# A change to a kernel

A Trainium2 kernel in raw Bass. Each change is traced through the code before it is run; then its result is given, and at the end why.

## The inputs

The reference program's inputs, by name, type and shape:

~~~text
x: float32 [8, 512, 512]
ctx_2048: float32 [8, 512, 1024]
itok_Bx1_68_817: int32 [8, 1]
mask_BxS2_ik0: int32 [8, 512]
g_xattn: float32 [2]
g_ffn: float32 [2]
L0_xattn_b: float32 [512]
L0_ffn_weight: float32 [512, 512]
L0_ffn_aux_weight1: float32 [512, 512]
L0_ffn_aux_weight2: float32 [512, 512]
L0_ffn_bias: float32 [512]
L1_xattn_b: float32 [1]
L1_ffn_w_gate: float32 [1536, 512]
L1_ffn_w_up: float32 [1536, 512]
L1_ffn_w_down: float32 [512, 1536]
~~~

## The kernel

This version passes the check below. Parts that the changes do not touch are left out, as marked.

~~~python
from contextlib import ExitStack
import concourse.bass as bass
import numpy as np
from concourse import mybir
F32 = mybir.dt.float32
F32R = mybir.dt.float32r
BF16 = mybir.dt.bfloat16
F16 = mybir.dt.float16
I32 = mybir.dt.int32
I16 = mybir.dt.int16
U16 = mybir.dt.uint16
ALU = mybir.AluOpType
ACT = mybir.ActivationFunctionType
AX = mybir.AxisListType
RMAX = bass.bass_isa.ReduceOp.max
P = 128
B, S, D = 8, 512, 512
T = S // P
C = D // P
# ... lines 20 to 35 stand in the diff
class Held:
    def __init__(self, sem):
        self.act, self.dve, self.pool, self.sp = (sem("held_" + e) for e in ("act", "dve", "pool", "sp"))
def bank_of(what):
    if what[0].endswith("_turn") and what[0] != "f_turn":
        return "ad"[what[2] % 2]
    if what[0] == "f_turn":
        return "a"
    return "d" if what[0] == "f_mm" and what[2] == 1 else None
def holds(what):
# ... lines 46 to 81 stand in the diff
        assert len(used) == len(set(used)), jobs
# ... lines 83 to 101 stand in the diff
        self.bi = None if pair is None else 2 * pair + par
        self.next_par = 0 if pair is None else 1 - par
        self.next_b = 0 if pair is None else (2 * pair + 1 if par == 0 else (2 * pair + 2) % B)
    def count(self, numbers, what, each=1, more=0):
        pre, per = numbers
        if self.bi is None:
            return OFF + each * pre[what] + more
        return self.bi * (each * len(per)) + each * (len(pre) + per[what]) + more + OFF
    def unit(self, u):
# ... lines 111 to 116 stand in the diff
    w_in = [sb(f"w_in{k}", [P, C, D], F32) for k in range(4)]
    w_leftT = sb("w_leftT", [P, C, P], F32)
    loaded = sem("w_loaded")
    turned = sem("w_turned")
    done = sem("w_done")
    moved = sem("w_moved")
    def pe_program(pe):
        pe.wait_ge(loaded, 16 * 4)
        for n in range(2 * C):
# ... lines 126 to 151 left out
def phase1(nc, sb, sem, held, dram, gates, banks, ident, w_ffn):
    iota = sb("iota", [P, S], F32)
    half = sb("half", [P, 1], F32)
    b0_row = sb("b0_row", [P, S], F32)
    b1_col = sb("b1_col", [P, 1], F32)
    ffn_bias = sb("ffn_bias", [P, D], F32)
    seq_i = sb("seq_i", [P, B], I32)
    seq_f = sb("seq_f", [P, B], F32)
    nbias = sb("nbias", [P, 2, 2, S], F32)
    x = sb("x", [P, 2, T, D], F32)
    kv = sb("kv", [P, 2, 2 * D], F32)
    kT = sb("kT", [P, 2, H0, S], F32R)
    v = sb("v", [P, 2, T, 3, D], BF16)
    v_rest = sb("v_rest", [P, D], F32)
    qT = [sb("q0T", [P, 2, H0, P], F32R), sb("q1T", [P, 2, H0, P], F32R)]
    parts = {j: sb("parts_" + j, [P, H0, 3, DH0], F32R) for j in ("q", "k")}
# ... lines 168 to 179 stand in the diff
    o_sb = [sb("o_sb0", [P, D], F32), sb("o_sb1", [P, D], F32)]
    ymax = sb("ymax", [P, T], F32)
    yall = dram["yall"]
    s_bank, pT_bank, o_bank, misc = banks[0:2], banks[2:4], banks[4:6], {"a": banks[6], "d": banks[7]}
    consts_in = sem("consts_in")
    gates_ready = sem("gates_ready")
    seq_ready = sem("seq_ready")
    x_in = [sem("x_in0"), sem("x_in1")]
    kv_in = [sem("kv_in0"), sem("kv_in1")]
    mask_in = sem("mask_in")
    x_store, y_store = sem("x_store"), sem("y_store")
# ... lines 191 to 193 left out
    exp_done = sem("exp_done")
    pT_ready = sem("pT_ready")
    hi_done = sem("hi_done")
    lo_done = sem("lo_done")
    pv_done = sem("pv_done")
    filled = {"a": sem("a_filled"), "d": sem("d_filled")}
    freed = {"a": sem("a_freed"), "d": sem("d_freed")}
    stats = {j: sem("stats_" + j) for j in NORMS}
    rs_step = {j: sem("rs_step_" + j) for j in NORMS}
    normed = {j: sem("normed_" + j) for j in NORMS}
    hi_part = {j: sem("hi_part_" + j) for j in parts}
    lo_part = {j: sem("lo_part_" + j) for j in parts}
    v_step = sem("v_step")
    end_step = [sem("end_step0"), sem("end_step1")]
    x_step = [sem("x_step0"), sem("x_step1")]
    f_tanh = sem("f_tanh")
    f_step = sem("f_step")
    y_max = sem("y_max")
# ... lines 212 to 214 left out
    def x_tile(place, j, t):
        if j == "q":
            layer, t = t
            par, t = (place.par, t) if layer else tile_of_q0(place, t)
        else:
            par = place.par
        return x[:, par, t, :]
    def emptied(what, place):
        if what[0] == "f_turn":
            return xnT[:, :, :].rearrange("p c i -> p (c i)"), misc["a"][:, :]
        kind, a, g = what
        bank = misc[bank_of(what)][0:ST, :].rearrange("p (k i) -> p k i", k=4)
        if kind == "k_turn":
            return kT[0:ST, place.next_par, 4 * g:4 * g + 4, P * a:P * a + P], bank
        layer, t = a
        t = t if layer else tile_of_q0(place, t)[1]
        return qT[layer][0:ST, t % 2, 4 * g:4 * g + 4, :], bank
    def wait_turned(eng, place, j, what):
        jobs = PROLOGUE if place.bi is None else JOBS
        turns = [w for w in jobs if w[0] == j + "_turn"]
        before = [w for w in turns if jobs.index(w) < jobs.index(what)]
        if not before and place.bi is None:
            return
        for k in "ad":
            w = [w for w in (before or turns) if bank_of(w) == k][-1]
            n = place.count(BANK_NO[k], w, 1, 1)
            eng.wait_ge(filled[k], n if before else n - len(BANK_NO[k][1]))
    def pe_job(pe, place, what):
        kind, k = what[0], bank_of(what)
        if kind in ("q_turn", "k_turn"):
            j, g = kind[0], what[2]
            if g == 0:
                no, w = (KV_NO, ("kv_split", what[1])) if j == "k" else (NORM_NO[j], ("norm", j, what[1]))
                pe.wait_ge(hi_part[j], place.count(no, w, 1, 1))
                pe.wait_ge(lo_part[j], place.count(no, w, 1, 1))
            pe.wait_ge(freed[k], place.count(BANK_NO[k], what))
            for n in range(4):
                h = 4 * g + n
                src = parts[j][:, h, :, :].bitcast(F32).rearrange("p a d -> p (a d)")
                last = nc.tensor.transpose(misc[k][0:ST, P * n:P * n + P], src, ident[:, :])
            last.then_inc(filled[k], 1)
        elif kind == "f_turn":
            pe.wait_ge(normed["f"], place.count(NORM_NO["f"], ("norm", "f", what[1]), 1, 1))
            pe.wait_ge(freed["a"], place.count(BANK_NO["a"], what))
            for c in range(C):
                last = nc.tensor.transpose(misc["a"][:, P * c:P * c + P], xn["f"][:, P * c:P * c + P], ident[:, :])
            last.then_inc(filled["a"], 1)
        elif kind == "f_mm":
            if what[2] == 0:
                pe.wait_ge(freed["a"], place.count(BANK_NO["a"], ("f_turn", what[1]), 1, 1))
                pe.wait_ge(freed["d"], place.count(BANK_NO["d"], ("f_mm", what[1], 1)))
            for c in range(2 * what[2], 2 * what[2] + 2):
                last = nc.tensor.matmul(misc["d"][:, :], xnT[:, c, :], w_ffn[:, c, :], start=(c == 0), stop=(c == C - 1))
            if what[2] == 1:
                last.then_inc(filled["d"], 1)
    def pe_scores(pe, place, u):
        _, layer, t, h = UNITS[u]
        if h == 0:
            job = t if layer else t - 1
            for k, g in (("a", G - 2), ("d", G - 1)):
                if job >= 0:
                    pe.wait_ge(freed[k], place.count(BANK_NO[k], ("q_turn", (layer, job), g), 1, 1))
                else:
                    pe.wait_ge(freed[k], place.bi * len(BANK_NO[k][1]) + (len(BANK_NO[k][0]) + OFF))
            if u == 0:
                pe.wait_ge(v_step, place.bi * (4 * T) + (4 * T + OFF))
        pe.wait_ge(exp_done, place.unit(u - 2))
        stacks = [2 * h, 2 * h + 1] if layer else [h]
        for n, k in enumerate(stacks):
            last = nc.tensor.matmul(s_bank[u % 2][:, :], qT[layer][0:ST, t % 2, k, :],
                                    kT[0:ST, place.par, k, :], start=(n == 0), stop=(n == len(stacks) - 1))
        last.then_inc(s_ready, 1)
    def pe_turn(pe, place, u):
        pe.wait_ge(exp_done, place.unit(u))
        pe.wait_ge(lo_done, place.unit(u - 2))
        for c in range(T):
            last = nc.tensor.transpose(pT_bank[u % 2][:, P * c:P * c + P], p[:, u % 2, P * c:P * c + P], ident[:, :])
        last.then_inc(pT_ready, 1)
    def pe_values(pe, place, u):
        k, layer, t, h = UNITS[u]
        dh = DH1 if layer else DH0
        if h == 0:
            was = SEGMENTS[k - 2]
            pe.wait_ge(end_step[was[0]], place.nth(3 * T, 3 * was[1] + 3 - (3 * T if k < 2 else 0)))
# ... lines 299 to 305 stand in the diff
    def pe_program(pe):
        for s in (s_ready, pT_ready, pv_done, *filled.values()):
            pe.sem_inc(s, OFF)
# ... lines 309 to 333 stand in the diff
            wait_turned(act, place, "k", what)
            split_high("k", kv[:, kc % 2, 0:D])
        elif bank_of(what) == "a":
            act.wait_ge(filled["a"], place.count(BANK_NO["a"], what, 1, 1))
            if kind == "f_turn":
                act.wait_ge(filled["d"], place.count(BANK_NO["d"], ("f_mm", what[1], 1)))
            out, bank = emptied(what, place)
            nc.scalar.activation(out, bank, ACT.Copy).then_inc(freed["a"], 1)
        elif kind == "f_out":
            act.wait_ge(freed["d"], place.count(BANK_NO["d"], ("f_mm", what[1], 1), 1, 1))
            nc.scalar.activation(f_out[:, :], f_out[:, :], ACT.Tanh).then_inc(f_tanh, 1)
    def high_and_low(j):
        if j == "k":
            return parts[j][:, :, 0:2, :], parts[j][:, :, 2, :]
        return parts[j][:, :, 0:3:2, :], parts[j][:, :, 1, :]
    def split_high(j, src):
        src = src.rearrange("p (h d) -> p h d", h=H0).unsqueeze(2).broadcast_to([P, H0, 2, DH0])
        nc.scalar.activation(high_and_low(j)[0], src, ACT.Copy).then_inc(hi_part[j], 1)
    def kv_loaded(place, kc):
        n = kc // 2 + 1
        return 16 * n if place.bi is None else place.bi * 32 + 16 * (2 + n)
    def act_exp(act, place, u):
        _, layer, t, h = UNITS[u]
        act.wait_ge(max_ready, place.unit(u))
        act.wait_ge(pT_ready, place.unit(u - 2))
        if h == 0:
            act.wait_ge(end_step[layer], place.nth(3 * T, 3 * t - 3))
        nc.scalar.activation(p[:, u % 2, :], s_bank[u % 2][:, :], ACT.Exp, bias=nmax[:, u % 4:u % 4 + 1], scale=-1.0,
# ... lines 362 to 386 stand in the diff
        dve.wait_ge(exp_done, place.unit(u - 4))
        dve.sem_inc(held.dve, 1)
        out = s_bank[u % 2][:, :]
        nc.vector.tensor_tensor_reduce(out, out, nbias[:, place.par, layer, :], 1.0, BIG, ALU.add, ALU.min,
# ... lines 391 to 398 stand in the diff
        if kind == "norm":
            j, t = what[1:]
            if j == "q" and t == (0, T - 1):
                par = place.next_par
                if place.bi is None:
                    dve.wait_ge(x_in[0], 16)
                else:
                    dve.wait_ge(x_in[par], place.pair * 16 + (16 if par else 32))
            elif j == "f":
                dve.wait_ge(x_step[0], place.nth(T, t + 1))
            elif j == "q" and t[0] == 1:
                dve.wait_ge(f_step, place.nth(2 * T, 2 * t[1] + 2))
            elif j == "y":
# ... lines 412 to 418 stand in the diff
            dve.wait_ge(filled["d"], place.count(BANK_NO["d"], what, 1, 1))
            out, bank = emptied(what, place)
            nc.vector.tensor_copy(out, bank).then_inc(freed["d"], 1)
        elif kind in ("end0", "end1"):
            layer, t = int(kind[3]), what[1]
            dh, heads = (DH1, H1) if layer else (DH0, H0)
            k, u = SEGMENTS.index((layer, t)), END[layer, t] - 1
            dve.wait_ge(exp_done, place.unit(u))
            nc.vector.reciprocal(rinv[layer][:, :], rsum[layer][:, t % 2, :]).then_inc(end_step[layer], 1)
            dve.wait_ge(end_step[layer], place.nth(3 * T, 3 * t + 1))
            nc.vector.tensor_scalar(rinv[layer][:, :], rinv[layer][:, :], gates[:, layer:layer + 1], None,
                                    ALU.mult).then_inc(end_step[layer], 1)
            dve.wait_ge(end_step[layer], place.nth(3 * T, 3 * t + 2))
            dve.wait_ge(pv_done, place.unit(u))
            dve.wait_ge(x_step[layer], place.nth(T, t))
            nc.vector.tensor_tensor(o_sb[layer][:, :].rearrange("p (h d) -> p h d", h=heads),
                                    o_bank[k % 2][:, :].rearrange("p (h d) -> p h d", h=heads),
                                    rinv[layer][:, :].unsqueeze(2).broadcast_to([P, heads, dh]),
                                    ALU.mult).then_inc(end_step[layer], 1)
        elif kind == "f_mm" and what[2] == 1:
            dve.wait_ge(filled["d"], place.count(BANK_NO["d"], what, 1, 1))
            dve.wait_ge(f_step, place.nth(2 * T, 2 * what[1]))
            nc.vector.tensor_tensor(f_out[:, :], misc["d"][:, :], ffn_bias[:, :], ALU.add).then_inc(freed["d"], 1)
        elif kind == "y_out":
            t = what[1]
            dve.wait_ge(normed["y"], place.count(NORM_NO["y"], ("norm", "y", t), 1, 1))
            nc.vector.tensor_reduce(yall[:, bass.ds(place.bi * T + t, 1)], xn["y"][:, :], AX.X, ALU.max,
                                    apply_absolute_value=True).then_inc(y_max, 1)
        elif kind == "bias":
            par = place.next_par
            col = seq_f[:, 0:1] if place.bi is None else seq_f[:, bass.ds(place.next_b, 1)]
            dve.wait_ge(mask_in, 16 if place.bi is None else place.bi * 16 + 32)
            nc.vector.tensor_scalar(nbias[:, par, 0, :], iota[:, :], col, MASK0, ALU.is_ge, ALU.mult).then_inc(bias_step, 1)
            nc.vector.tensor_scalar(nbias[:, par, 1, :], mask_row(par), -MASK1, MASK1, ALU.mult, ALU.add).then_inc(bias_step, 1)
            dve.wait_ge(bias_step, place.count(BIAS_NO, what, 4, 2))
            nc.vector.tensor_tensor(nbias[:, par, 0, :], nbias[:, par, 0, :], b0_row[:, :], ALU.subtract).then_inc(bias_step, 1)
            nc.vector.tensor_scalar(nbias[:, par, 1, :], nbias[:, par, 1, :], b1_col[:, 0:1], None,
                                    ALU.subtract).then_inc(bias_step, 1)
            dve.wait_ge(bias_step, place.count(BIAS_NO, what, 4, 4))
    def dve_program(dve):
        for s in (max_ready, lo_done, freed["d"], *stats.values(), y_max, bias_step):
            dve.sem_inc(s, OFF)
        for s in end_step:
            dve.sem_inc(s, OFF)
        dve.wait_ge(consts_in, N_CONSTS)
        nc.vector.tensor_copy(seq_f[:, :], seq_i[:, :]).then_inc(seq_ready, 1)
        nc.vector.memset(half[:, :], -0.5).then_inc(seq_ready, 1)
        dve.wait_ge(seq_ready, 2)
# ... lines 467 to 482 stand in the diff
        nc.gpsimd.tensor_tensor(low, src.rearrange("p (h d) -> p h d", h=H0), high[:, :, 0, :].bitcast(F32),
# ... lines 484 to 516 stand in the diff
            split_low(pool, place, "k", KV_NO, what, kv[:, kc % 2, 0:D])
            vals, out = kv[:, kc % 2, D:2 * D], v[:, place.next_par, kc]
            if place.bi is not None:
                pool.wait_ge(pv_done, place.unit(-1))
            pool.sem_inc(held.pool, 1)
            nc.gpsimd.tensor_scalar(out[:, 0, :], vals, 1.0, 1.0, ALU.mult, ALU.mult).then_inc(v_step, 1)
            pool.wait_ge(v_step, place.count(KV_NO, what, 4, 1))
            nc.gpsimd.tensor_tensor(v_rest[:, :], vals, out[:, 0, :], ALU.subtract).then_inc(v_step, 1)
            pool.wait_ge(v_step, place.count(KV_NO, what, 4, 2))
            pool.sem_inc(held.pool, 1)
            nc.gpsimd.tensor_scalar(out[:, 1, :], v_rest[:, :], 1.0, 1.0, ALU.mult, ALU.mult).then_inc(v_step, 1)
            pool.wait_ge(v_step, place.count(KV_NO, what, 4, 3))
            nc.gpsimd.tensor_tensor(out[:, 2, :], v_rest[:, :], out[:, 1, :], ALU.subtract).then_inc(v_step, 1)
            pool.wait_ge(v_step, place.count(KV_NO, what, 4, 4))
        elif kind in ("end0", "end1"):
            layer, t = int(kind[3]), what[1]
            xt = x[:, place.par, t, :]
            pool.wait_ge(end_step[layer], place.nth(3 * T, 3 * t + 3))
            nc.gpsimd.tensor_tensor(xt, xt, o_sb[layer][:, :], ALU.add).then_inc(x_step[layer], 1)
        elif kind == "f_out":
            t = what[1]
            xt = x[:, place.par, t, :]
            pool.wait_ge(f_tanh, place.nth(T, t + 1))
            pool.sem_inc(held.pool, 1)
            nc.gpsimd.tensor_scalar(f_out[:, :], f_out[:, :], gates[:, 2:3], 1.0, ALU.mult, ALU.mult).then_inc(f_step, 1)
# ... lines 542 to 559 stand in the diff
        return ap.partition_broadcast(P)
    def sp_program(sp):
        sp.sem_inc(x_store, 16)
        sp.sem_inc(y_store, 16)
        sp.dma_start(iota[:, :], dram["iota"].partition_broadcast(P)).then_inc(consts_in, 16)
        sp.dma_start(b0_row[:, :], dram["L0_xattn_b"].partition_broadcast(P)).then_inc(consts_in, 16)
        sp.dma_start(b1_col[:, :], dram["L1_xattn_b"].partition_broadcast(P)).then_inc(consts_in, 16)
        sp.dma_start(ffn_bias[:, :], dram["L0_ffn_bias"].partition_broadcast(P)).then_inc(consts_in, 16)
        sp.dma_start(seq_i[:, :], dram["itok_Bx1_68_817"].rearrange("b o -> (b o)").partition_broadcast(P)).then_inc(consts_in, 16)
# ... lines 569 to 572 left out
        for kc in range(T):
            load_kv(sp, Place(), kc)
        with sp.Fori(0, B // 2) as pair:
            for par in (0, 1):
                place = Place(pair, par)
                sp.wait_ge(x_store, place.bi * (16 * T) + 16)
                sp.wait_ge(x_step[1], place.nth(T, 0))
                sp.dma_start(x[:, 1 - par, :, :], rows(dram["x"], place.next_b)).then_inc(x_in[1 - par], 16)
                sp.wait_ge(max_ready, place.unit(-1))
                sp.dma_start(mask_row(1 - par), dram["mask_BxS2_ik0"][place.next_b].partition_broadcast(P)).then_inc(mask_in, 16)
                for what in JOBS:
                    if what[0] == "kv_split":
                        load_kv(sp, place, what[1])
                    elif what[0] == "y_out":
                        t = what[1]
                        sp.wait_ge(x_step[1], place.nth(T, t + 1))
                        sp.dma_start(dram["x_mid"][place.bi * T + t], x[:, par, t, :]).then_inc(x_store, 16)
                        sp.wait_ge(normed["y"], place.count(NORM_NO["y"], ("norm", "y", t), 1, 1))
                        sp.dma_start(dram["y_mid"][place.bi * T + t], xn["y"][:, :]).then_inc(y_store, 16)
        sp.wait_ge(x_store, 16 * (B * T + 1))
        sp.wait_ge(y_store, 16 * (B * T + 1))
    def load_kv(sp, place, kc):
        if place.bi is not None or kc >= 2:
            what = ("kv_split", kc)
            sp.wait_ge(hi_part["k"], place.count(KV_NO, what, 1, -1))
            sp.sem_inc(held.sp, 1)
            sp.wait_ge(v_step, place.count(KV_NO, what, 4, -4))
        sp.dma_start(kv[:, kc % 2, :], dram["ctx_2048"][place.next_b, P * kc:P * kc + P, :]).then_inc(kv_in[kc % 2], 16)
    return pe_program, act_program, dve_program, pool_program, sp_program
I = 1536
N_BLK = B * S // 512
# ... lines 604 to 614 left out
class Turns:
    def __init__(self, nc, sb, sem, held, name, banks, ident):
# ... lines 617 to 620 left out
        self.scale = sb(name + "_scale", [P, 2, D // WBLK], F32)
# ... lines 622 to 632 left out
    def quantise_x(self, dve, n, half_n, k, x_inv):
        dve.wait_ge(self.loaded[k], 16 * half_n + 16)
        self.nc.vector.tensor_scalar(self.raw[:, k, :], self.raw[:, k, :], x_inv[:, 0:1], ROUND,
                                     ALU.mult, ALU.add).then_inc(self.quantised, 1)
    def quantise_w(self, dve, n, half_n, n4, k):
        size, scale, inv = self.size[:, k, :], self.scale[:, k, :], self.inv[:, k, :]
# ... lines 639 to 643 left out
        self.nc.vector.tensor_scalar(scale, size, 1.0 / WMAX, TINY, ALU.mult, ALU.max).then_inc(self.w_step, 1)
        dve.wait_ge(self.w_step, n4 + 2 + OFF)
        self.nc.vector.reciprocal(inv, scale).then_inc(self.w_step, 1)
        dve.wait_ge(self.w_step, n4 + 3 + OFF)
        blocks = self.raw[:, k, :].rearrange("p (b w) -> p b w", w=WBLK)
        self.nc.vector.tensor_tensor(blocks, blocks, inv.unsqueeze(2).broadcast_to([P, D // WBLK, WBLK]),
                                     ALU.mult).then_inc(self.w_step, 1)
# ... lines 651 to 653 left out
    def restore_x(self, pool, n, k):
# ... lines 655 to 657 left out
        self.nc.gpsimd.tensor_scalar(self.src[:, k, :], self.raw[:, k, :], -ROUND, 1.0, ALU.add,
                                     ALU.mult).then_inc(self.restored, 1)
    def restore_w(self, pool, n, k):
        pool.wait_ge(self.quantised, n + 1 + OFF)
        pool.wait_ge(self.turned, n - 1 + OFF)
        self.nc.gpsimd.tensor_tensor(self.src[:, k, :].rearrange("p (b w) -> p b w", w=WBLK),
                                     self.raw[:, k, :].rearrange("p (b w) -> p b w", w=WBLK),
                                     self.scale[:, k, :].unsqueeze(2).broadcast_to([P, D // WBLK, WBLK]),
                                     ALU.mult).then_inc(self.restored, 1)
# ... lines 667 to 673 left out
    def put_high(self, act, n, k, out):
        act.wait_ge(self.turned, n + 1 + OFF)
        act.sem_inc(self.held.act, 1)
        self.nc.scalar.activation(out, self.banks[k][:, :].rearrange("p (c i) -> p c i", i=P),
                                  ACT.Copy).then_inc(self.high, 1)
    def put_low(self, dve, n, k, out, high):
        dve.wait_ge(self.high, n + 1 + OFF)
        self.nc.vector.tensor_tensor(out, self.banks[k][:, :].rearrange("p (c i) -> p c i", i=P),
                                     high.bitcast(F32), ALU.subtract).then_inc(self.low, 1)
    def start(self, engines):
        for eng, s in (("dve", self.quantised), ("dve", self.w_step), ("dve", self.low), ("pool", self.restored),
                       ("pe", self.turned), ("act", self.high)):
            if eng in engines:
                engines[eng].sem_inc(s, OFF)
class Scales:
# ... lines 689 to 694 left out
    def mult(self, dve, out, a, b):
        self.then(dve, self.nc.vector.tensor_scalar(out[:, 0:1], a[:, 0:1], b if isinstance(b, float) else b[:, 0:1],
                                                    None, ALU.mult))
    def scale(self, dve, scale, size, unit, c):
# ... lines 699 to 702 left out
def quantised_products(nc, sb, sem, held, dram, banks, ident, sc, w_hl, name, acc_name, gate_q, weights, gates):
# ... lines 704 to 735 left out
    def sp_program(sp):
# ... lines 737 to 742 left out
        def block(blk, par):
            items = {s: rest for s, *rest in x_items(blk, 1 - par)}
# ... lines 745 to 759 left out
    def pe_program(pe):
# ... lines 761 to 769 left out
        def block(blk, par):
            items = {s: rest for s, *rest in x_items(blk, 1 - par)}
# ... lines 772 to 788 left out
    def act_program(act):
# ... lines 790 to 800 left out
        def block(blk, par):
            items = {s: rest for s, *rest in x_items(blk, 1 - par)}
            for s in range(PAIRS):
# ... lines 804 to 813 left out
                if up:
# ... lines 815 to 817 left out
                    nc.scalar.activation(gq, work[:, s % 2, :], ACT.Copy, scale=sc["gate_c"][:, 0:1]).then_inc(gate_done, 1)
                    act.wait_ge(gate_done, u + 1 + OFF)
                    act.sem_inc(held.act, 1)
                    nc.scalar.activation(work[:, s % 2, :], gq, ACT.Sigmoid, scale=sc["gate_scale"][:, 0:1]).then_inc(sigmoid_done, 1)
        each_block(act, block)
    def dve_program(dve):
# ... lines 824 to 843 left out
        def block(blk, par):
            items = {s: rest for s, *rest in x_items(blk, 1 - par)}
            for s in range(PAIRS):
# ... lines 847 to 855 left out
                if up:
                    dve.wait_ge(gate_done, u + 1 + OFF)
                    dve.wait_ge(sig_step, 2 * u + 2 + OFF)
                    nc.vector.tensor_tensor(work[:, s % 2, :], gate_q[:, bass.ds(u, 1), :].rearrange("p a i -> p (a i)"),
                                            work[:, s % 2, :], ALU.mult).then_inc(g2_done, 1)
# ... lines 861 to 877 left out
    def pool_program(pool):
# ... lines 879 to 890 left out
        def block(blk, par):
            items = {s: rest for s, *rest in x_items(blk, 1 - par)}
# ... lines 893 to 914 left out
def product_sizes(nc, sb, sem, held, dram, banks, ident, sc, w_hl, gate_q, gates):
# ... lines 916 to 939 left out
    def sp_program(sp):
# ... lines 941 to 945 left out
        def load(n, slot):
            sp.dma_start(up_f[:, slot, :].rearrange("p (u i) -> p u i", u=2),
                         dram["up"][bass.ds(2 * n, 2)].rearrange("u p i -> p u i")).then_inc(up_in[slot], 16)
# ... lines 949 to 963 left out
    def act_program(act):
# ... lines 965 to 970 left out
        def group(n, par, two):
# ... lines 972 to 974 left out
            nc.scalar.activation(work[:, par, :], gq(n), ACT.Sigmoid, scale=sc["gate_scale"][:, 0:1]).then_inc(sigmoid_done, 1)
            act.wait_ge(up_in[par], 16 * two + 16)
            act.wait_ge(stored[par], 16 * two + 16)
            nc.scalar.activation(up_q[:, par, :], up_f[:, par, :], ACT.Copy, scale=sc["up_c"][:, 0:1]).then_inc(up_quantised, 1)
            act.wait_ge(g2_done, n + 1 + OFF)
            act.sem_inc(held.act, 1)
            nc.scalar.activation(gq(n), work[:, par, :], ACT.Copy, scale=sc["g2_c"][:, 0:1]).then_inc(g2_quantised, 1)
        each_group(act, group)
    def dve_program(dve):
# ... lines 984 to 993 left out
        def group(n, par, two):
            dve.wait_ge(sig_step, 2 * n + 2 + OFF)
            nc.vector.tensor_tensor(work[:, par, :], gq(n), work[:, par, :], ALU.mult).then_inc(g2_done, 1)
            dve.wait_ge(g2_quantised, n + 1 + OFF)
            dve.wait_ge(up_quantised, n + 1 + OFF)
            nc.vector.tensor_tensor(up_f[:, par, :], gq(n), up_q[:, par, :], ALU.mult).then_inc(o_done, 1)
# ... lines 1000 to 1157 left out
def build(nc, dram):
    with ExitStack() as ctx:
# ... lines 1160 to 1163 left out
        sb = buffers(ctx)
# ... lines 1165 to 1169 left out
        banks = [ctx.enter_context(nc.psum_tensor(f"bank{k}", [P, 512], F32)) for k in range(8)]
# ... lines 1171 to 1212 left out
~~~

## The check

Each version is built for the chip and then run in the instruction-level simulator with its race detector on. The run must end, and the outputs must be finite and agree with the reference within bounds. A version can fail by a data race, a semaphore race, a deadlock, NaN or inf, wrong values, a read of memory that it has not written, or a refusal by the build. The simulator fills memory that was never written with NaN and refuses most reads of bytes that still belong to an earlier tile. The race detector takes semaphore waits and drains, with what follows from them, as order. Queue order serves between TensorE's matmuls and transposes, except in the row-tile case below; on another engine it does not order a compute instruction's write after an earlier compute instruction's read, whatever the distance. It also counts as data races, when nothing orders them, two engines on one PSUM bank and 32-partition quadrant, reads included; two matmuls from different row tiles of one tiling mode into one bank and quadrant; and two Pool instructions in which different Q7 cores both read or both write the same 16 partitions, the cores being counted from each operand's start partition. A wait on an engine's compute instruction covers its earlier compute instructions. Most reads of SBUF or PSUM bytes last written under another tensor's name are refused, padding included.

## Change 1, to the kernel above

~~~diff
--- before.py
+++ after.py
@@ -20,16 +20,16 @@
 H0, H1 = 16, 8
 DH0, DH1 = D // H0, D // H1
 G = H0 // 4
-OFF = 4
+OFF = 8
 EPS = 1e-5
 MASK0, MASK1 = 1e12, 1e30
 BIG = 3e38
-SEGMENTS = [(0, 0), (0, 1), (1, 0), (0, 2), (0, 3), (1, 1), (1, 2), (1, 3)]
+SEGMENTS = [(layer, t) for layer in (0, 1) for t in range(T)]
 UNITS = [(k, layer, t, h) for k, (layer, t) in enumerate(SEGMENTS) for h in range(H1 if layer else H0)]
 NU = len(UNITS)
 START = {seg: next(u for u, x in enumerate(UNITS) if x[0] == k) for k, seg in enumerate(SEGMENTS)}
 END = {seg: START[seg] + (H1 if seg[0] else H0) for seg in SEGMENTS}
-LAG_T, LAG_LO, LAG_PV = 1, 2, 3
+LAG_T, LAG_LO, LAG_PV = 2, 3, 4
 ST = 3 * DH0
 NORMS = ("q", "f", "y")
 Q_SCALE = (-DH0 ** -0.5, -DH1 ** -0.5)
@@ -46,36 +46,44 @@
     return "d" if what[0] == "f_mm" else bank_of(what)
 def schedule():
     at = {}
+    def free_from(slot, bank):
+        while any(holds(w) == bank for k in (-1, 0, 1) for w in at.get(slot + k, [])):
+            slot += 1
+        return slot
     def put(slot, *what):
         at.setdefault(slot, []).append(what)
+    def norm(slot, j, t):
+        put(slot, "norm", j, t)
+        put(slot + 1, "norm2", j, t)
+        put(slot + 3, "xn", j, t)
+    def queries(slot, t, turn):
+        norm(slot, "q", t)
+        put(slot + 4, "q_split", t)
+        for g in range(G):
+            put(free_from(turn, "ad"[g % 2]), "q_turn", t, g)
     for t in range(T):
         e = END[0, t] + LAG_PV
         put(e, "end0", t)
-        put(e + 1, "norm", "f", t)
-        put(e + 3, "f_turn", t)
-        put(e + 4, "f_mm", t, 0)
-        put(e + 5, "f_mm", t, 1)
-        put(e + 7, "f_out", t)
-        put(e + 8, "norm", "q", (1, t))
-        for g in range(G):
-            put(e + 10 + g // 2, "q_turn", (1, t), g)
+        norm(e + 2, "f", t)
+        put(e + 6, "f_turn", t)
+        put(e + 8, "f_mm", t, 0)
+        put(e + 9, "f_mm", t, 1)
+        put(e + 11, "f_out", t)
         e = END[1, t] + LAG_PV
         put(e, "end1", t)
-        put(e + 1, "norm", "y", t)
-        put(e + 2, "y_out", t)
-        s = (START[0, t + 1] if t + 1 < T else NU) - 8
-        put(s, "norm", "q", (0, t))
-        for g in range(G):
-            put(s + 3 + g // 2, "q_turn", (0, t), g)
+        norm(e + 2, "y", t)
+        put(e + 6, "y_out", t)
+    for t, slot in enumerate((2, 12, 28, NU - 10)):
+        queries(slot, (0, t), slot + 6)
+    for t in range(T):
+        slot = END[0, t] + LAG_PV + (13 if t else 17)
+        queries(slot, (1, t), max(slot + 6, END[1, t - 2] + 1 if t >= 2 else 0))
     put(30, "bias")
     for kc in range(T):
-        slot = 20 + 14 * kc
+        slot = 16 + 16 * kc
         put(slot, "kv_split", kc)
-        slot += 3
         for g in range(G):
-            slot += 1
-            while any(holds(w) == "ad"[g % 2] for w in at.get(slot, [])):
-                slot += 1
+            slot = free_from(slot + (2 if g else 6), "ad"[g % 2])
             put(slot, "k_turn", kc, g)
     for jobs in at.values():
         used = [holds(w) for w in jobs if holds(w)]
@@ -83,19 +91,22 @@
     return at
 AT = schedule()
 JOBS = [w for s in sorted(AT) for w in AT[s]]
-STEPS = max(AT) + 2
+WRAP = max(AT) + 2 - NU
+assert all(w[0] in ("end1", "y_out") or w[1] == "y" for s, jobs in AT.items() if s >= NU - 1 for w in jobs)
 PROLOGUE = [("bias",)]
 for _kc in range(T):
     PROLOGUE += [("kv_split", _kc)] + [("k_turn", _kc, g) for g in range(G)]
-PROLOGUE += [("norm", "q", (0, T - 1))] + [("q_turn", (0, T - 1), g) for g in range(G)]
+PROLOGUE += [("norm", "q", (0, T - 1)), ("norm2", "q", (0, T - 1)), ("xn", "q", (0, T - 1)), ("q_split", (0, T - 1))] + [("q_turn", (0, T - 1), g) for g in range(G)]
 def number(want):
     return tuple({w: n for n, w in enumerate(w for w in jobs if want(w))} for jobs in (PROLOGUE, JOBS))
 BANK_NO = {k: number(lambda w: bank_of(w) == k) for k in "ad"}
 NORM_NO = {j: number(lambda w: w[:2] == ("norm", j)) for j in NORMS}
 KV_NO = number(lambda w: w[0] == "kv_split")
 BIAS_NO = number(lambda w: w[0] == "bias")
-def jobs_at(slot):
-    return [w for w in AT.get(slot - 1, []) if bank_of(w)] + [w for w in AT.get(slot, []) if not bank_of(w)]
+def emptying_at(slot):
+    return [w for w in AT.get(slot - 1, []) if bank_of(w)]
+def others_at(slot):
+    return [w for w in AT.get(slot, []) if not bank_of(w)]
 class Place:
     def __init__(self, pair=None, par=0):
         self.pair, self.par = pair, par
@@ -111,6 +122,25 @@
         return self.bi * NU + (u + 1 + OFF)
     def nth(self, per, k):
         return self.bi * per + (k + OFF)
+def run_slots(eng, slot):
+    def batch(now, after):
+        for s in range(WRAP, NU):
+            slot(s, now, None)
+        for s in range(WRAP):
+            slot(s, after, now)
+    for s in range(WRAP):
+        slot(s, Place(0, 0), None)
+    with eng.Fori(0, B // 2 - 1) as pair:
+        batch(Place(pair, 0), Place(pair, 1))
+        batch(Place(pair, 1), Place(pair + 1, 0))
+    pair = B // 2 - 1
+    batch(Place(pair, 0), Place(pair, 1))
+    batch(Place(pair, 1), None)
+def units_at(s, now, before, lag=0):
+    place, u = (now, s - lag) if s >= lag else (before, s - lag + NU)
+    return [(place, u)] if place else []
+def steps_at(s, now, before, jobs_at=lambda s: AT.get(s, [])):
+    return [(before, w) for w in jobs_at(s + NU) if before] + [(now, w) for w in jobs_at(s) if now]
 def tile_of_q0(place, t):
     return (place.par, t + 1) if t + 1 < T else (place.next_par, 0)
 def fold_weights(nc, sb, sem, dram, banks, ident, w_ffn):
@@ -168,12 +198,12 @@
     xn = {j: sb("xn_" + j, [P, D], F32) for j in NORMS}
     stat = {j: sb("stat_" + j, [P, 6], F32) for j in NORMS}
     mv = {j: sb("mv_" + j, [P, 2], F32) for j in NORMS}
-    rstd = {j: sb("rstd_" + j, [P, 3], F32) for j in NORMS}
+    rstd = {j: sb("rstd_" + j, [P, 4], F32) for j in NORMS}
     xnT = sb("xnT", [P, C, P], F32)
     f_out = sb("f_out", [P, D], F32)
     p = sb("p", [P, 2, S], F32)
-    pT_hi = sb("pT_hi", [P, 3, S], F16)
-    pT_lo = sb("pT_lo", [P, 2, S], F16)
+    pT_hi = sb("pT_hi", [P, 4, S], F16)
+    pT_lo = sb("pT_lo", [P, 3, S], F16)
     nmax = sb("nmax", [P, 4], F32)
     rsum = [sb("rsum0", [P, 2, H0], F32), sb("rsum1", [P, 2, H1], F32)]
     rinv = [sb("rinv0", [P, H0], F32), sb("rinv1", [P, H1], F32)]
@@ -299,7 +329,7 @@
         pe.wait_ge(lo_done, place.unit(u))
         terms = [(c, part, n) for c in range(T) for part, n in ((0, 0), (0, 1), (0, 2), (1, 0), (1, 1))]
         for i, (c, part, n) in enumerate(terms):
-            pT = pT_lo[:, u % 2, :] if part else pT_hi[:, u % 3, :]
+            pT = pT_lo[:, u % 3, :] if part else pT_hi[:, u % 4, :]
             last = nc.tensor.matmul(o_bank[k % 2][:, dh * h:dh * h + dh], pT[:, P * c:P * c + P],
                                     v[:, place.par, c, n, dh * h:dh * h + dh], start=(i == 0), stop=(i == len(terms) - 1))
         last.then_inc(pv_done, 1)
@@ -309,25 +339,35 @@
         pe.wait_ge(consts_in, N_CONSTS)
         for what in PROLOGUE:
             pe_job(pe, Place(), what)
-        with pe.Fori(0, B // 2) as pair:
-            for par in (0, 1):
-                place = Place(pair, par)
-                for s in range(STEPS):
-                    if s < NU:
-                        pe_scores(pe, place, s)
-                    if 0 <= s - LAG_T < NU:
-                        pe_turn(pe, place, s - LAG_T)
-                    for what in AT.get(s, []):
-                        pe_job(pe, place, what)
-                    if 0 <= s - LAG_PV < NU:
-                        pe_values(pe, place, s - LAG_PV)
+        def slot(s, now, before):
+            for place, u in units_at(s, now, before):
+                pe_scores(pe, place, u)
+            for place, u in units_at(s, now, before, LAG_PV):
+                pe_values(pe, place, u)
+            for place, u in units_at(s, now, before, LAG_T):
+                pe_turn(pe, place, u)
+            for place, what in steps_at(s, now, before):
+                pe_job(pe, place, what)
+        run_slots(pe, slot)
     def act_job(act, place, what):
         kind = what[0]
-        if kind == "norm" and what[1] in parts:
-            j = what[1]
-            act.wait_ge(normed[j], place.count(NORM_NO[j], what, 1, 1))
-            wait_turned(act, place, j, what)
-            split_high(j, xn[j][:, :])
+        if kind == "q_split":
+            act.wait_ge(normed["q"], place.count(NORM_NO["q"], ("norm", "q", what[1]), 1, 1))
+            wait_turned(act, place, "q", what)
+            split_high("q", xn["q"][:, :])
+        elif kind == "xn":
+            j, t = what[1:]
+            n, what = NORM_NO[j], ("norm", j, t)
+            if j in parts:
+                act.wait_ge(lo_part[j], place.count(n, what))
+            elif j == "f":
+                act.wait_ge(filled["a"], place.count(BANK_NO["a"], ("f_turn", (t - 1) % T), 1, 1 - (len(BANK_NO["a"][1]) if t == 0 else 0)))
+            else:
+                act.wait_ge(y_max, place.count(n, what))
+                act.wait_ge(y_store, place.bi * (16 * T) + 16 * (t + 1))
+            act.wait_ge(rs_step[j], place.count(n, what, 4, 4))
+            nc.scalar.activation(xn[j][:, :], x_tile(place, j, t), ACT.Identity, bias=rstd[j][:, 3:4],
+                                 scale=rstd[j][:, 2:3]).then_inc(normed[j], 1)
         elif kind == "kv_split":
             kc = what[1]
             act.wait_ge(kv_in[kc % 2], kv_loaded(place, kc))
@@ -362,25 +402,25 @@
                              accum_out=rsum[layer][:, t % 2, h:h + 1]).then_inc(exp_done, 1)
     def act_hi(act, place, u):
         act.wait_ge(pT_ready, place.unit(u))
-        act.wait_ge(pv_done, place.unit(u - 3))
-        nc.scalar.activation(pT_hi[:, u % 3, :], pT_bank[u % 2][:, :], ACT.Copy).then_inc(hi_done, 1)
+        act.wait_ge(pv_done, place.unit(u - 4))
+        nc.scalar.activation(pT_hi[:, u % 4, :], pT_bank[u % 2][:, :], ACT.Copy).then_inc(hi_done, 1)
     def act_program(act):
-        for s in (exp_done, hi_done, freed["a"], *hi_part.values(), f_tanh):
+        for s in (exp_done, hi_done, freed["a"], *hi_part.values(), *normed.values(), f_tanh):
             act.sem_inc(s, OFF)
         act.wait_ge(consts_in, N_CONSTS)
         nc.scalar.activation(gates[:, :], gates[:, :], ACT.Tanh).then_inc(gates_ready, 1)
         for what in PROLOGUE:
             act_job(act, Place(), what)
-        with act.Fori(0, B // 2) as pair:
-            for par in (0, 1):
-                place = Place(pair, par)
-                for s in range(STEPS):
-                    if s < NU:
-                        act_exp(act, place, s)
-                    if 0 <= s - LAG_T < NU:
-                        act_hi(act, place, s - LAG_T)
-                    for what in jobs_at(s):
-                        act_job(act, place, what)
+        def slot(s, now, before):
+            for place, u in units_at(s, now, before):
+                act_exp(act, place, u)
+            for place, u in units_at(s, now, before, LAG_T):
+                act_hi(act, place, u)
+            for place, what in steps_at(s, now, before, emptying_at):
+                act_job(act, place, what)
+            for place, what in steps_at(s, now, before, others_at):
+                act_job(act, place, what)
+        run_slots(act, slot)
     def dve_max(dve, place, u):
         _, layer, t, h = UNITS[u]
         dve.wait_ge(s_ready, place.unit(u))
@@ -391,8 +431,8 @@
                                        nmax[:, u % 4:u % 4 + 1]).then_inc(max_ready, 1)
     def dve_lo(dve, place, u):
         dve.wait_ge(hi_done, place.unit(u))
-        dve.wait_ge(pv_done, place.unit(u - 2))
-        nc.vector.tensor_tensor(pT_lo[:, u % 2, :], pT_bank[u % 2][:, :], pT_hi[:, u % 3, :],
+        dve.wait_ge(pv_done, place.unit(u - 3))
+        nc.vector.tensor_tensor(pT_lo[:, u % 3, :], pT_bank[u % 2][:, :], pT_hi[:, u % 4, :],
                                 ALU.subtract).then_inc(lo_done, 1)
     def dve_job(dve, place, what):
         kind = what[0]
@@ -412,7 +452,9 @@
                 dve.wait_ge(x_step[1], place.nth(T, t + 1))
             dve.wait_ge(normed[j], place.count(NORM_NO[j], what))
             nc.vector.bn_stats(stat[j][:, :], x_tile(place, j, t)).then_inc(stats[j], 1)
-            dve.wait_ge(stats[j], place.count(NORM_NO[j], what, 2, 1))
+        elif kind == "norm2":
+            j, t = what[1:]
+            dve.wait_ge(stats[j], place.count(NORM_NO[j], ("norm", j, t), 2, 1))
             dve.sem_inc(held.dve, 1)
             nc.vector.bn_aggr(mv[j][:, :], stat[j][:, :]).then_inc(stats[j], 1)
         elif bank_of(what) == "d" and kind != "f_mm":
@@ -467,16 +509,16 @@
         dve.wait_ge(gates_ready, 1)
         for what in PROLOGUE:
             dve_job(dve, Place(), what)
-        with dve.Fori(0, B // 2) as pair:
-            for par in (0, 1):
-                place = Place(pair, par)
-                for s in range(STEPS):
-                    if s < NU:
-                        dve_max(dve, place, s)
-                    if 0 <= s - LAG_LO < NU:
-                        dve_lo(dve, place, s - LAG_LO)
-                    for what in jobs_at(s):
-                        dve_job(dve, place, what)
+        def slot(s, now, before):
+            for place, u in units_at(s, now, before):
+                dve_max(dve, place, u)
+            for place, u in units_at(s, now, before, LAG_LO):
+                dve_lo(dve, place, u)
+            for place, what in steps_at(s, now, before, emptying_at):
+                dve_job(dve, place, what)
+            for place, what in steps_at(s, now, before, others_at):
+                dve_job(dve, place, what)
+        run_slots(dve, slot)
     def split_low(pool, place, j, numbers, what, src):
         pool.wait_ge(hi_part[j], place.count(numbers, what, 1, 1))
         high, low = high_and_low(j)
@@ -484,33 +526,25 @@
                                 ALU.subtract).then_inc(lo_part[j], 1)
     def pool_job(pool, place, what):
         kind = what[0]
-        if kind == "norm":
+        if kind == "norm2":
             j, t = what[1:]
-            n = NORM_NO[j]
+            n, what = NORM_NO[j], ("norm", j, t)
             pool.wait_ge(stats[j], place.count(n, what, 2, 2))
             pool.wait_ge(normed[j], place.count(n, what))
             pool.sem_inc(held.pool, 1)
             nc.gpsimd.tensor_scalar(rstd[j][:, 0:1], mv[j][:, 1:2], EPS, None, ALU.add).then_inc(rs_step[j], 1)
-            pool.wait_ge(rs_step[j], place.count(n, what, 3, 1))
+            pool.wait_ge(rs_step[j], place.count(n, what, 4, 1))
             nc.gpsimd.tensor_tensor(rstd[j][:, 1:2], rstd[j][:, 0:1], half[:, :], ALU.pow).then_inc(rs_step[j], 1)
-            pool.wait_ge(rs_step[j], place.count(n, what, 3, 2))
+            pool.wait_ge(rs_step[j], place.count(n, what, 4, 2))
             pool.sem_inc(held.pool, 1)
             nc.gpsimd.tensor_scalar(rstd[j][:, 2:3], rstd[j][:, 1:2], Q_SCALE[t[0]] if j == "q" else 1.0, None,
                                     ALU.mult).then_inc(rs_step[j], 1)
-            pool.wait_ge(rs_step[j], place.count(n, what, 3, 3))
-            if j in parts:
-                pool.wait_ge(lo_part[j], place.count(n, what))
-            elif j == "f":
-                pool.wait_ge(filled["a"], place.count(BANK_NO["a"], ("f_turn", (t - 1) % T), 1, 1 - (len(BANK_NO["a"][1]) if t == 0 else 0)))
-            else:
-                pool.wait_ge(y_max, place.count(n, what))
-                pool.wait_ge(y_store, place.bi * (16 * T) + 16 * (t + 1))
+            pool.wait_ge(rs_step[j], place.count(n, what, 4, 3))
             pool.sem_inc(held.pool, 1)
-            nc.gpsimd.tensor_scalar(xn[j][:, :], x_tile(place, j, t), mv[j][:, 0:1], rstd[j][:, 2:3], ALU.subtract,
-                                    ALU.mult).then_inc(normed[j], 1)
-            if j in parts:
-                pool.wait_ge(normed[j], place.count(n, what, 1, 1))
-                split_low(pool, place, j, n, what, xn[j][:, :])
+            nc.gpsimd.tensor_scalar(rstd[j][:, 3:4], mv[j][:, 0:1], rstd[j][:, 2:3], -1.0, ALU.mult,
+                                    ALU.mult).then_inc(rs_step[j], 1)
+        elif kind == "q_split":
+            split_low(pool, place, "q", NORM_NO["q"], ("norm", "q", what[1]), xn["q"][:, :])
         elif kind == "kv_split":
             kc = what[1]
             pool.wait_ge(kv_in[kc % 2], kv_loaded(place, kc))
@@ -542,18 +576,16 @@
             pool.wait_ge(f_step, place.nth(2 * T, 2 * t + 1))
             nc.gpsimd.tensor_tensor(xt, xt, f_out[:, :], ALU.add).then_inc(f_step, 1)
     def pool_program(pool):
-        for s in (*rs_step.values(), *normed.values(), *lo_part.values(), v_step, *x_step, f_step):
+        for s in (*rs_step.values(), *lo_part.values(), v_step, *x_step, f_step):
             pool.sem_inc(s, OFF)
         pool.wait_ge(seq_ready, 2)
         pool.wait_ge(gates_ready, 1)
         for what in PROLOGUE:
             pool_job(pool, Place(), what)
-        with pool.Fori(0, B // 2) as pair:
-            for par in (0, 1):
-                place = Place(pair, par)
-                for s in range(STEPS):
-                    for what in AT.get(s, []):
-                        pool_job(pool, place, what)
+        def slot(s, now, before):
+            for place, what in steps_at(s, now, before):
+                pool_job(pool, place, what)
+        run_slots(pool, slot)
     def rows(ap, b):
         return ap[b].rearrange("(t p) d -> p t d", p=P)
     def spread(ap, n):
~~~

### Trace

**Step 1, hunks in order.**
- Constants: `OFF` 4→8, `SEGMENTS` becomes layer 0 then layer 1, and the lags become 2, 3, 4.
- `schedule()`: adds `free_from`; norms split into `norm`, `norm2`, `xn`, `q_split`; all slots move.
- `WRAP` replaces `STEPS`; `PROLOGUE` grows; `jobs_at` splits into `emptying_at` and `others_at`.
- `run_slots`: the first `WRAP` slots of a batch carry the tail of the previous one.
- `rstd` is 4 wide, `pT_hi` 4 deep, `pT_lo` 3 deep.
- PE, ACT, DVE and Pool programs go through `slot`; `xn` moves from Pool to ACT as an Identity activation.
- `normed` gets its starting `OFF` from ACT; `rs_step` counts 4 per norm.

**Step 2, constants.** NU = 4·16 + 4·8 = 96. `START[0,t]` = 16t and `START[1,t]` = 64+8t. `END[0,t]` = 16, 32, 48, 64; `END[1,t]` = 72, 80, 88, 96. The last job is `y_out` of t=3 at 96+4+6 = 106, so WRAP = 108−96 = 12.

**Step 3, the unit pipeline.** In slot s, PE does scores(s), values(s−4), turn(s−2); ACT does exp(s), hi(s−2); DVE does max(s), lo(s−3). exp(s) waits `pT_ready` of s−2, produced in the same PE slot without needing exp(s). turn(s−2) needs lo(s−4), from DVE slot s−1. hi waits `place.unit(u - 4)`, and its ring is `u % 4`; lo waits u−3 with ring `u % 3`. values(s−4) needs lo(s−4), one slot earlier. The rings and waits agree.

**Step 4, norm on ACT.** Is the new bias written before it is read? Pool writes `rstd[j][:, 3:4]` as the fourth `rs_step`, and ACT waits `place.count(n, what, 4, 4)`. It holds −mean·scale, so x·scale+bias is right. The next Pool `norm2` waits `normed` of the previous norm, so `rstd` is not overwritten early. `normed` is raised by ACT and gets its `OFF` there, so that closes too. The purpose of `held` is not decided by the printed lines.

**Step 5, fixed slots of the FFN jobs.** With e = END[0,t]+4 = 20, 36, 52, 68, `f_turn` lies at e+6 = 26, 42, 58, 74 (bank a). `f_mm` lies at e+8 and e+9 = 28/29, 44/45, 60/61, 76/77, and `holds` gives "d" for both. `free_from` rejects a slot if it or a neighbour holds the same bank.

**Step 6, query turns.** Each group starts its search at the same `turn`.
- (0,0), (0,1), (0,2): 8/8/10/10, 18/18/20/20, 34/34/36/36.
- (1,0), from 43: g0 on a is blocked by 42 until 44; g1 on d is blocked by 44/45 until 47; g2 46; g3 49.
- (1,1), from 55: g0 55, g1 55, g2 60, g3 57.
- (1,2), norm at 65, split at 69, turn = max(71, 73) = 73: g0 on a is blocked by 74 until 76; g1 on d finds 72..74 empty, so 73; g2 78; g3 passes 73, 76, 77 and lands at 79.
- (1,3): 87/87/89/89, split at 85. (0,3): 92/92/94/94, split at 90.

So for (1,2) group 1 runs before group 0, and group 3 runs one slot before its scores at START[1,2] = 80. Both need following.

**Step 7, key turns.** kc=1 splits at 32. g0: 38. g1: 40. g2 searches from 42 on a: 42 is `f_turn`, 44 and 46 are query turns, so 48. g3 searches from 50 on d: 49 holds a query turn, so 51. kc=2 splits at 16+32 = 48. Does that split wait for g3 of kc=1? `wait_turned` takes `before = [w for w in turns if jobs.index(w) < jobs.index(what)]`; g3 at 51 comes after the split in `JOBS`. For bank d the last one before is g1 at 40. ACT therefore waits only for g1 on d and g2 on a (put at 48 before the split), then `split_high("k", ...)` overwrites `parts["k"]`, and Pool's `split_low` follows after `hi_part` alone. PE still has heads 12 to 15 of chunk 1 to transpose at slot 51.

**Step 8, is that read ordered with the writes?** The PE `k_turn` waits `hi_part` and `lo_part` only under `if g == 0`, so g3 waits only `freed["d"]`. For ACT's write: PE slot 51 has passed exp(49), which follows ACT's slot 48, so that write is ordered, though it destroys the data. For Pool's low write, a path from Pool after its slot 48 to PE by slot 51 is needed. DVE's `norm` of q (1,1) at 49 waits `f_step`, from Pool's `f_out` at 47, earlier than the split. Pool's `norm2` at 50 reaches ACT only at `xn`, slot 52. No path exists, so Pool's write of `parts_k` and PE's read at slot 51 are unordered in batch 0.

**Step 9, group 1 of (1,2) at 73.** The waits on `hi_part["q"]` and `lo_part["q"]` again belong to g0, at 76. ACT's split at 69 is covered by exp(71). Pool's `split_low` at 69 would reach PE through Pool's `norm2` of f at 71, but ACT waits that only in `xn` at 73, after exp(73). The k_turn g0 at 70 waits `lo_part["k"]` from Pool slot 64, which is earlier. This is a second unordered read of Pool's bytes.

**Step 10, group 3 of (1,2) at 79.** `pe_scores(80)` has h=0 and waits `freed["d"]` for `("q_turn", (1,2), 3)`. DVE empties it through `emptying_at(80)`, after `dve_max(80)`, which waits `s_ready` of unit 80. That needs `pe_scores(80)` itself. PE and DVE wait on each other: a certain hang at slot 80 of batch 0.

**Step 11, other places briefly.** `x` reload: SP passed `normed["y"]` for t=3 and `x_store` before reloading, so those reads are covered. `qT[1]` buffer 0 is rewritten from slot 73 on, after scores up to 71; `filled` covers these earlier PE reads. The last batch ends with `batch(Place(pair, 1), None)`, and the assert leaves only y jobs for the tail.

**Step 12, weighing.** Three faults come from one cause: `free_from` reorders turn groups and pushes them late. In batch 0 the unordered accesses to `parts_k` (slot 51) and `parts_q` (slot 73) are met before the hang at slot 80. Overwritten key heads would give wrong values, but the run should not reach the comparison. The forecast is a data race reported first; the hang is the alternative if races are reported only after a completed run.

Verdict before the run: it fails with a data race (chance of passing: 3 in 100).

### Result

The version failed with a data race.

~~~text
RaceCondition: Single-core race (core 0)
READ(parts_k) without proper synchronization with prior op WRITE(parts_k) which is Pool instruction #75, but this READ is only synchronized with Pool instructions through #74.
Prior Instruction I-22383 :  PL TensorTensor wait:S[hi_part_k]>=R[Pool_tmp_22380] out=[dt.float32r@parts_k_set+64:[[1536, 128], [96, 16], [1, 32]]] in=[dt.float32@kv_set:[[2048, 128], [1, 512]], dt.float32@parts_k_set:[[1536, 128], [96, 16], [1, 32]]] op=AluOpType.subtract  update:S[lo_part_k]++1
Current Instruction I-6110 :  PE Matmult wait:S[d_freed]>=R[PE_tmp_6004] out=[dt.float32@bank7_set:[[512, 96], [1, 128]]] in=[dt.float32@ident_set:[[128, 128], [1, 128]], dt.float32@parts_k_set+1152:[[1536, 128], [1, 96]]] start_tensor_calc=True stop_tensor_calc=True is_transpose=True tile_size=(128, 128) tile_position=(0, 0) 
~~~

## Trying a fix

Step 8 found it: the PE read at `parts_k_set+1152` is head 12, group 3 at slot 51; Pool #75 is the low write of slot 48. Splits must follow their predecessor's last turn; steps 9 and 10, and (1,3)'s turns at 87/89 against scores 88, need mending too.

~~~diff
--- before.py
+++ after.py
@@ -56,8 +56,9 @@
         put(slot, "norm", j, t)
         put(slot + 1, "norm2", j, t)
-        put(slot + 3, "xn", j, t)
+        put(slot + 2, "xn", j, t)
     def queries(slot, t, turn):
         norm(slot, "q", t)
-        put(slot + 4, "q_split", t)
+        put(slot + 3, "q_split", t)
+        turn = free_from(turn, "a")
         for g in range(G):
             put(free_from(turn, "ad"[g % 2]), "q_turn", t, g)
@@ -77,9 +78,10 @@
         queries(slot, (0, t), slot + 6)
     for t in range(T):
-        slot = END[0, t] + LAG_PV + (13 if t else 17)
-        queries(slot, (1, t), max(slot + 6, END[1, t - 2] + 1 if t >= 2 else 0))
+        slot = END[0, t] + LAG_PV + (12 if t else 17)
+        queries(slot, (1, t), max(slot + 4, END[1, t - 2] if t >= 2 else 0))
     put(30, "bias")
+    slot = 0
     for kc in range(T):
-        slot = 16 + 16 * kc
+        slot = max(16 + 16 * kc, slot + 1)
         put(slot, "kv_split", kc)
         for g in range(G):
~~~

Key splits move to 16, 32, 57, 70, after last turns at 31, 56, 69; the final key turn is 88. Group 0 now leads each query: (1,2) turns at 72, 72, 76, 74 and (1,3) at 84, 84, 86, 86, emptied before scores 80 and 88. WRAP stays 12. `xn` and `q_split` come one slot earlier, still behind their waits. The remaining risk is a fault in later batches or left-out lines, so passing is likely, not sure. Chance of passing: 77 in 100.

The patched version passed the check.

The run confirms that the patched version has no reported race or hang; it was not run on a chip. The patch cures the fault: the key splits at 16 and 32 stay, and those at 48 and 64 move to 57 and 70. No hunk was tested alone. "One slot earlier" is false for queries (1,1) to (1,3): their `xn` and `q_split` come two earlier. No printed assert yet guards the turn deadlines inside a batch.

## Why change 1 failed

The rule comes from the check and the message: a write and a read of the same bytes on two engines need an order that follows from semaphore waits or drains. Here the read belongs before the write, since the write brings the next chunk. For every split but a batch's first, `wait_turned` looks only at turns earlier in `JOBS`, so it guards a refill only when every reader of the old chunk stands before the split. Those wait lines also stand in the first kernel; there the lines that the diff removes put the last turns of chunks 0 to 2 at 27, 43 and 56, before the next splits at 34, 48 and 62.

A chip would be harmed (not run): the high parts of heads 12 to 15 of chunk 1 are replaced before their transpose, the low parts may be, and engines run unsynchronized, as the Trainium skill's big-picture page states.

The trace in hindsight. Steps 7 and 8 decided it.

Step 1, "all slots move": `bias` stays at 30, and the split of chunk 2 stays at 48. Step 11, "leaves only y jobs for the tail": the assert also admits `end1`, at slot 100 for t=3. Its "from slot 73 on" is one slot early, since a turn at 73 is emptied at 74. Step 12, "from one cause: `free_from` reorders turn groups and pushes them late", holds for the key groups only in its second half: they stay in order (38, 40, 48, 51) but come late, while the next split's slot is fixed. kc=2 groups 2 and 3 (66, 68) also pass the split at 64, which the trace missed. Step 6 lists the (1,3) turns but follows only (1,2), so the count of three faults leaves out the hang at unit 88.

Recounted, the second race (73 before 76) and the hang at slot 80 stand; no run shows them. In the patched version group 3 of (1,2), at 74, still precedes group 2, at 76. That is harmless: they use different banks, and group 0 has made the waits. Reporting before the hang is settled.

To carry over. When a scheduler may postpone the readers of a single buffer, place the next writer after the last reader: waits that are chosen from job order, or made only at the first group, protect only while all readers precede the next refill and the first group leads.
